# A change to a kernel

A Trainium2 kernel in raw Bass. Each change is traced through the code before it is run; then its result is given, and at the end why.

## The inputs

From the reference program:

~~~python
kernel_name = 'mk_prb_d1_jaxref_r8_7fc496'
~~~

The reference program's inputs, by name, type and shape:

~~~text
L0_attn_x: float32 [16, 256, 256]
L0_attn_Wq: float32 [256, 256]
L0_attn_Wkv: float32 [256, 64]
L0_attn_Wk: float32 [64, 256]
L0_attn_Wv: float32 [64, 256]
L0_attn_Wo: float32 [256, 256]
L0_ffn_gate_W_packed: int32 [2048, 128]
L0_ffn_gate_scales: float32 [2048, 8]
L0_ffn_up_W_packed: int32 [2048, 128]
L0_ffn_up_scales: float32 [2048, 8]
L0_ffn_down_W_packed: int32 [256, 1024]
L0_ffn_down_scales: float32 [256, 64]
~~~

## The kernel

This version passes the check below. Parts that the changes do not touch are left out, as marked.

~~~python
import numpy as np
import concourse.bass as bass
import concourse.mybir as mybir
from concourse.alu_op_type import AluOpType as ALU
from contextlib import ExitStack
ACT = mybir.ActivationFunctionType
F32, F16, U16, I32 = mybir.dt.float32, mybir.dt.float16, mybir.dt.uint16, mybir.dt.int32
P = 128
B, S, D = 16, 256, 256
H, HD = 16, 16
L = 64
WINDOW, PERSIST = 128, 16
MLP, BLOCK = 2048, 32
TT = S // P
KT = D // P
STEPS = 16
CHUNKS = MLP // (2 * P)
IN_FLIGHT = 2
PAIRS = H // 2
GROUPS = 4
EPS = 1e-5
UP = 256.0
# ... lines 23 to 28 stand in the diff
GELU_SLOPE = 0.7978845608028654
GATE, UPW, DOWNW = range(3)
CONSTANTS = 5
ZEROED = 9
def some(count):
    return not isinstance(count, int) or count > 0
def at_most(count, most):
    return min(count, most) if isinstance(count, int) else count
def layer(nc, x, wq, wkv, wk, wv, wo, packed, scales, out):
    ctx = ExitStack()
    with ctx:
        def sb(name, shape, dtype=F32):
            return ctx.enter_context(nc.sbuf_tensor(name, shape, dtype))
        def bank(name):
            return ctx.enter_context(nc.psum_tensor(name, [P, 512], F32))
        def sem(name):
            return ctx.enter_context(nc.semaphore(name))
# ... lines 46 to 60 left out
        A_WQ, A_WKV, A_WK, A_WV, A_WO, A_END = 0, 512, 768, 1024, 1280, 1792
        aw = sb("aw", [P, A_END])
# ... lines 63 to 74 left out
        m16 = sb("m16", [P, 2, 2, 4], F16)
        m_rows = sb("m_rows", [16, P], F16)
# ... lines 77 to 83 stand in the diff
        inter = sb("inter", [P, 2, S])
        i_hi = sb("i_hi", [P, 4, S], F16)
        i_lo = sb("i_lo", [P, 4, S], F16)
        ffn = sb("ffn", [P, TT * D])
# ... lines 88 to 101 stand in the diff
        mb = bank("mb")
        o_ps = bank("o_ps")
        s_late = bank("s_late")
        t_early = bank("t_early")
# ... lines 106 to 114 stand in the diff
        passed = sem("passed")
        x_loaded, res_loaded = sem("x_loaded"), sem("res_loaded")
        bn_done, aggr_done, stats_ready = sem("bn_done"), sem("aggr_done"), sem("stats_ready")
        rstd_done, xn_ready = sem("rstd_done"), sem("xn_ready")
        x_transposed, x_hi_done, x_split = sem("x_transposed"), sem("x_hi_done"), sem("x_split")
        lat_done, lat_hi_done, lat_split = sem("lat_done"), sem("lat_hi_done"), sem("lat_split")
        q_done, q_hi_done, q_split = sem("q_done"), sem("q_hi_done"), sem("q_split")
        k_done, k_hi_done, k_split = sem("k_done"), sem("k_hi_done"), sem("k_split")
        v_done, v_stored = sem("v_done"), sem("v_stored")
        q_rows_stored, k_rows_stored = sem("q_rows_stored"), sem("k_rows_stored")
        s_loaded, t_loaded = sem("s_loaded"), sem("t_loaded")
        s_early_done, s_late_done = sem("s_early_done"), sem("s_late_done")
        max_early, max_late = sem("max_early"), sem("max_late")
        m_hi_done, m_split, m_turned = sem("m_hi_done"), sem("m_split"), sem("m_turned")
        m_copied, m_loaded = sem("m_copied"), sem("m_loaded")
        t_late_done, t_early_done = sem("t_late_done"), sem("t_early_done")
        clip_late, clip_early, exp_done = sem("clip_late"), sem("clip_early"), sem("exp_done")
# ... lines 132 to 138 stand in the diff
        i_hi_done, i_split, down_done = sem("i_hi_done"), sem("i_split"), sem("down_done")
        ffn_done, out_ready, out_stored = sem("ffn_done"), sem("out_ready"), sem("out_stored")
        def alone(eng):
            eng.sem_inc(passed, 1)
# ... lines 143 to 148 left out
        def late_pair(b, i):
            return (b, (i - 7) // 2) if i >= 7 else (b - 1, (i + 9) // 2)
# ... lines 151 to 154 left out
        def exists(b, first, last_batch):
            return not isinstance(b, int) or first <= b <= last_batch
        block = ctx.enter_context(nc.Block())
        @block.sync
        def _(sp):
            def load_tokens(b):
                if some(b):
                    sp.wait_ge(xn_ready, TT * b)
                    alone(sp)
                sp.dma_start(x_in[:, :, :], x_tok[b]).then_inc(x_loaded, 16)
            def load_residual(b):
                if some(b):
                    sp.wait_ge(ffn_done, b)
                    alone(sp)
                sp.dma_start(x_res[:, :, :], x_tok[b]).then_inc(res_loaded, 16)
            def store_queries(b, par):
                sp.wait_ge(q_split, b + 1)
                rows = q_dram[par].rearrange("t p c s -> p t c s")
                sp.dma_start(rows[:, :, 0:2, :], q_pieces[:, :, :, :]).then_inc(q_rows_stored, 16)
                sp.dma_start(rows[:, :, 2, :], q_pieces[:, :, 0, :]).then_inc(q_rows_stored, 16)
            def store_keys(b, par):
                sp.wait_ge(k_split, b + 1)
                rows = k_dram[par].rearrange("t p c s -> p t c s")
                sp.dma_start(rows[:, :, 0, :], k_pieces[:, :, 0, :]).then_inc(k_rows_stored, 16)
                sp.dma_start(rows[:, :, 1:3, :], k_pieces[:, :, :, :]).then_inc(k_rows_stored, 16)
            def rows_of(dram, par):
# ... lines 181 to 191 stand in the diff
                sp.dma_start(q_pair[:, par].rearrange("p t g s -> p (t g) s"), both(q_dram, par)).then_inc(s_loaded, 16)
                sp.wait_ge(k_rows_stored, 32 * (b + 1))
# ... lines 194 to 200 stand in the diff
                if u == 0:
                    sp.wait_ge(t_loaded, 16 * LOADS * (b + 1))
                    alone(sp)
                sp.wait_ge(m_copied, GROUPS * b + u + 1)
                alone(sp)
                t, g = u // 2, 2 * (u % 2)
# ... lines 207 to 250 stand in the diff
            sp.dma_start(aw[:, A_WQ:A_WKV].rearrange("p (t n) -> p t n", t=KT),
                         wq.rearrange("(p t) n -> p t n", t=KT)).then_inc(aw_loaded[0], 16)
            def load_chunk(c):
                if c >= IN_FLIGHT:
                    sp.wait_ge(w_float[c - IN_FLIGHT], 1)
                sp.dma_start(pk[:, c % IN_FLIGHT, :], packed[:, c, :]).then_inc(pk_loaded[c], 16)
                sp.dma_start(sc[:, c % IN_FLIGHT, :],
                             scales[:, c:c + 1, :].to_broadcast([P // 16, 16, 3 * S])).then_inc(pk_loaded[c], 16)
            load_chunk(0)
            for c0, w in ((A_WK, wk), (A_WV, wv)):
                sp.dma_start(aw[:, c0:c0 + D], w.rearrange("(c l) n -> c l n", c=1).to_broadcast([2, L, D])).then_inc(aw_loaded[1], 16)
            load_chunk(1)
            sp.wait_ge(rows_ready, 2)
# ... lines 264 to 295 stand in the diff
                                        wf[:, c % 2].rearrange("p a n -> p (a n)"),
                                        w_hi[:, c].rearrange("p a m n -> p (a m n)"), ALU.subtract).then_inc(w_ready, 1)
            def inverse_deviation(b):
                pool.wait_ge(stats_ready, 2 * (b + 1))
                nc.gpsimd.tensor_tensor(rstd[:, :], ve[:, :], minus_half[:, :], ALU.pow).then_inc(rstd_done, 1)
            def norm_tokens(b, t):
# ... lines 302 to 304 left out
                alone(pool)
                nc.gpsimd.tensor_scalar(xn[:, t, :], x_in[:, t, :], nm[:, t:t + 1], rstd[:, t:t + 1],
                                        ALU.add, ALU.mult).then_inc(xn_ready, 1)
            def intermediate_lo(n, i):
# ... lines 309 to 314 stand in the diff
                both = pT[:, p % 4, 0:4, :]
                nc.gpsimd.affine_select(out=both, in_=both, compare_op=ALU.is_ge, fill=0.0, base=0,
                                        pattern=[[0, 4], [1, P]], channel_multiplier=-1)
            def cut_window(b, p):
                raw, cut = pT[:, p % 4, 4:6, :], pT[:, p % 4, 6:8, :]
                nc.gpsimd.affine_select(out=cut, in_=raw, compare_op=ALU.is_ge, fill=0.0, base=WINDOW - P - 1,
                                        pattern=[[0, 2], [-1, P]], channel_multiplier=1).then_inc(banded, 1)
                pool.wait_ge(banded, PAIRS * b + p + 1)
                alone(pool)
                nc.gpsimd.tensor_copy(pT[0:PERSIST, p % 4, 6:8, :], pT[0:PERSIST, p % 4, 4:6, :]).then_inc(masked, 1)
# ... lines 325 to 347 stand in the diff
                for i in range(STEPS):
                    slot(b, i, first, last, tail)
# ... lines 350 to 367 left out
            for o in range(2):
                pool.wait_ge(zeroed, 1 + 4 * o)
                rows = slice(64 * (1 - o), 64 * (1 - o) + 64)
                for z in (kz, qz):
                    for par in range(2):
# ... lines 373 to 385 stand in the diff
        def _(act):
            def hi_piece(dst, src, scale, done):
                nc.scalar.activation(dst, src, ACT.Copy, scale=scale).then_inc(done, 1)
            def weights_hi(c):
                act.wait_ge(w_float[c], 1)
# ... lines 391 to 394 left out
            def tokens_hi(b, par):
                act.wait_ge(x_transposed, b + 1)
                hi_piece(xT_hi[:, par], mb[:, :].rearrange("p (t s) -> p t s", t=KT), 1.0, x_hi_done)
            def latent_hi(b):
                if some(b):
                    act.wait_ge(v_done, b)
                act.wait_ge(lat_done, b + 1)
                hi_piece(lat[:, :], mb[:, 0:S], DOWN, lat_hi_done)
            def queries_hi(b):
                if some(b):
                    act.wait_ge(q_rows_stored, 32 * b)
                act.wait_ge(q_done, b + 1)
                hi_piece(q_pieces[:, :, 0, :], mb[:, :].rearrange("p (t s) -> p t s", t=2), DOWN, q_hi_done)
            def keys_hi(b):
                if some(b):
                    act.wait_ge(k_rows_stored, 32 * b)
                act.wait_ge(k_done, b + 1)
                hi_piece(k_pieces[:, :, 0, :], mb[:, :].rearrange("p (t s) -> p t s", t=2), DOWN, k_hi_done)
            def values_store(b, par):
                if some(GROUPS * (b - 1)):
                    act.wait_ge(pv_done, GROUPS * (b - 1))
# ... lines 416 to 422 stand in the diff
                    act.wait_ge(pv_done, 4 * b + p // 2 - 1)
                act.wait_ge(t_late_done, a + 1)
                nc.scalar.activation(to[:, 2:4, :], st[:, S:2 * S].rearrange("p (o s) -> p o s", o=2), ACT.Relu,
                                     scale=-1.0 / HD ** 0.5).then_inc(clip_late, 1)
                act.wait_ge(t_early_done, a + 1)
# ... lines 428 to 436 stand in the diff
                    act.wait_ge(m_loaded, 16 * MOVES * m)
                act.wait_ge(m_turned, m + 1)
                nc.scalar.activation(m_rows[:, :], o_ps[0:16, S:S + P // 2].bitcast(F16), ACT.Copy).then_inc(m_copied, 1)
            def copy_values(b, u):
                if some(2 * b + u // 2):
# ... lines 442 to 450 stand in the diff
                                     scale=GELU_CUBE ** 0.5 * MLP_DOWN).then_inc(sq_done, 1)
            def tanhs(n, i):
                if some(n - 1):
                    act.wait_ge(i_split, n - 1)
                act.wait_ge(poly_done, n + 1)
                nc.scalar.activation(inter[:, i % 2, :], poly[:, i % 2, :], ACT.Tanh, scale=GELU_SLOPE * MLP_DOWN).then_inc(th_done, 1)
            def intermediate_hi(n, i):
                if some(n - 3):
                    act.wait_ge(down_done, n - 3)
                act.wait_ge(inter_done, n + 1)
                hi_piece(i_hi[:, i % 4, :], inter[:, i % 2, :], 1.0, i_hi_done)
            def slot(b, par, i, first, last, tail):
                n = STEPS * b + i
                before = (i - 1) % STEPS
                if i % 4 == 0:
# ... lines 466 to 494 stand in the diff
                if first and i % 2 == 1 and i // 2 + 2 < CHUNKS:
# ... lines 496 to 498 left out
            def period(b, par, first=False, last=False, tail=False):
                for i in range(STEPS):
                    slot(b, par, i, first, last, tail)
# ... lines 502 to 507 left out
            queries_hi(0)
            keys_hi(0)
            weights_hi(0)
            act.wait_ge(zeroed, 1)
# ... lines 512 to 557 stand in the diff
                nc.vector.scalar_tensor_tensor(out=dst, in0=src, scalar=scale, in1=hi,
                                               op0=ALU.mult, op1=ALU.subtract).then_inc(done, 1)
# ... lines 560 to 562 left out
            def stats(b):
                dve.wait_ge(x_loaded, 16 * (b + 1))
                for t in range(TT):
                    op = nc.vector.bn_stats(bn[:, t, :], x_in[:, t, :])
                op.then_inc(bn_done, 1)
            def moments(b):
# ... lines 569 to 576 left out
            def tokens_lo(b, par):
                dve.wait_ge(x_hi_done, b + 1)
                lo_piece(xT_lo[:, par], mb[:, :].rearrange("p (t s) -> p t s", t=KT), xT_hi[:, par], 1.0, x_split)
            def latent_lo(b):
                dve.wait_ge(lat_hi_done, b + 1)
                lo_piece(lat[L:P, :], mb[L:P, 0:S], lat[L:P, :], DOWN, lat_split)
            def queries_lo(b):
                dve.wait_ge(q_hi_done, b + 1)
                lo_piece(q_pieces[:, :, 1, :], mb[:, :].rearrange("p (t s) -> p t s", t=2), q_pieces[:, :, 0, :], DOWN, q_split)
            def keys_lo(b):
                dve.wait_ge(k_hi_done, b + 1)
                lo_piece(k_pieces[:, :, 1, :], mb[:, :].rearrange("p (t s) -> p t s", t=2), k_pieces[:, :, 0, :], DOWN, k_split)
            def smallest(at, scores, masks, done, b, p):
                u, second = divmod(p, 2)
                for o in range(2):
                    width = scores.shape[1] // 2
                    op = nc.vector.tensor_tensor_reduce(out=unused[:, o, 0:width], in0=scores[:, width * o:width * o + width], in1=masks,
                                                        scale=-1.0 / MAX_UNIT, scalar=3e38, op0=ALU.add, op1=ALU.min,
# ... lines 595 to 600 left out
            def maxima_late(b, p):
                dve.wait_ge(s_late_done, PAIRS * b + p + 1)
                alone(dve)
                smallest(1, s_late[:, :], mask[:, P:3 * P], max_late, b, p)
            def split_maxima(b, u):
                m = GROUPS * b + u
                if some(m):
                    dve.wait_ge(m_turned, m)
                dve.wait_ge(max_early, 2 * m + 2)
                dve.wait_ge(max_late, 2 * m + 2)
# ... lines 611 to 625 stand in the diff
                                               in1=x_res[:, :, :].rearrange("p t d -> p (t d)"),
                                               op0=ALU.mult, op1=ALU.add).then_inc(ffn_done, 1)
            def add_attention(b):
                if some(16 * b):
                    dve.wait_ge(out_stored, 16 * b)
                dve.wait_ge(wo_done, b + 1)
                dve.wait_ge(ffn_done, b + 1)
                nc.vector.scalar_tensor_tensor(out=o_sb[:, :], in0=mb[:, :], scalar=DOWN, in1=ffn[:, :],
                                               op0=ALU.mult, op1=ALU.add).then_inc(out_ready, 1)
# ... lines 635 to 638 left out
            def twice_gelu(n, i):
                dve.wait_ge(th_done, n + 1)
                nc.vector.scalar_tensor_tensor(out=inter[:, i % 2, :], in0=inter[:, i % 2, :], scalar=1.0,
                                               in1=gu[i % 2][:, 0:S], op0=ALU.add, op1=ALU.mult).then_inc(gelu_done, 1)
            def gated(n, i):
# ... lines 644 to 646 left out
                nc.vector.scalar_tensor_tensor(out=inter[:, i % 2, :], in0=inter[:, i % 2, :], scalar=0.5 * MLP_DOWN * MLP_DOWN,
                                               in1=gu[i % 2][:, S:2 * S], op0=ALU.mult, op1=ALU.mult).then_inc(inter_done, 1)
            def slot(b, par, i, first, last, tail):
# ... lines 650 to 718 stand in the diff
                for i in range(STEPS):
                    slot(b, par, i, first, last, tail)
# ... lines 721 to 755 stand in the diff
                for j, (w, m) in enumerate(terms):
# ... lines 757 to 764 left out
            def aws(c0, c1):
# ... lines 766 to 773 stand in the diff
                op.then_inc(x_transposed, 1)
            def latent(b, par):
                pe.wait_ge(x_split, b + 1)
                product(mb[:, 0:S], [p for t in range(KT) for p in
                                     pieces(aws(A_WKV + P * t, A_WKV + P * t + P), xT(par, t))]).then_inc(lat_done, 1)
            def queries(b, par):
# ... lines 780 to 785 left out
            def keys(b):
# ... lines 787 to 791 left out
            def values(b):
                pe.wait_ge(k_split, b + 1)
# ... lines 794 to 803 stand in the diff
                    tokens = slice(P * tt, P * tt + P)
                    op = product(mb[:, D * tt:D * tt + D],
                                 [p for t in range(2) for p in
                                  pieces((o_hi[:, t, tokens], o_lo[:, t, tokens]), aws(A_WO + D * t, A_WO + D * t + D))])
# ... lines 808 to 887 left out
            def slot(b, par, i, first, last, tail):
                if i % 2 == 0 and not tail:
                    scores(b, par, i // 2)
                if i % 2 == 1:
                    pair = late_pair(b, i)
# ... lines 893 to 901 left out
                if i % 4 == 0:
                    group = maxima_of(b, i)
                    if exists(group[0], 0, B - 1):
                        turn_maxima(*group)
                if i % 4 == 3:
                    group = values_of(b, i)
# ... lines 908 to 925 stand in the diff
            pe.wait_ge(const_ready, 1)
            transpose_tokens(0)
            pe.wait_ge(aw_ready, 1)
            latent(0, 0)
            queries(0, 0)
            pe.wait_ge(aw_ready, 2)
            keys(0)
            values(0)
# ... lines 934 to 944 stand in the diff
    from concourse.bass_utils import run_bass_kernel_spmd as _run
    a = {k.removeprefix("L0_"): _np.asarray(v) for k, v in inputs.items()}
    def by_byte(w):
        return w.reshape(CHUNKS, P, 2, -1).transpose(3, 0, 2, 1).reshape(-1, CHUNKS, 2 * P)
# ... lines 949 to 962 left out
~~~

## The check

Each version is built for the chip and then run in the instruction-level simulator with its race detector on. The run must end, and the outputs must be finite and agree with the reference within bounds. A version can fail by a data race, a semaphore race, a deadlock, NaN or inf, wrong values, a read of memory that it has not written, or a refusal by the build. The simulator fills memory that was never written with NaN and refuses most reads of bytes that still belong to an earlier tile.

## Change 1, to the kernel above

~~~diff
--- before.py
+++ after.py
@@ -23,6 +23,7 @@
 DOWN = 1.0 / UP
 MLP_UP = 64.0
 MLP_DOWN = 1.0 / MLP_UP
+VALUE_UP = 2.0 ** 14 * MLP_UP
 MASKED = -1e30
 MAX_UNIT = 256.0
 GELU_CUBE = 0.044715
@@ -77,7 +78,8 @@
         pT = sb("pT", [P, 4, 8, P])
         o_raw = sb("o_raw", [P, 2, S])
         o_dense = aw[:, 0:2 * S].rearrange("p (t s) -> p t s", t=2)
-        s_dense = aw[:, 2 * S:4 * S].rearrange("p (t s) -> p t s", t=2)
+        r_dense = aw[:, 2 * S:4 * S].rearrange("p (t s) -> p t s", t=2)
+        sums = sb("sums", [P, 2, HD])
         o_hi = sb("o_hi", [P, 2, S], F16)
         o_lo = sb("o_lo", [P, 2, S], F16)
         poly = sb("poly", [P, 2, S])
@@ -88,14 +90,14 @@
         o_sb = sb("o_sb", [P, TT * D])
         pk = sb("pk", [P, IN_FLIGHT, 3 * S], I32)
         sc = sb("sc", [P, IN_FLIGHT, 3 * S])
-        code = sb("code", [P, 2, 3 * S], U16)
-        sign = sb("sign", [P, 2, 2, 3 * S], U16)
-        low = sb("low", [P, 2, 3 * S], F16)
+        moved = sb("moved", [P, 2, 3 * S], I32)
+        value = sb("value", [P, 2, 3 * S], U16)
         wf = sb("wf", [P, 2, 2, 3 * S])
         w_hi = sb("w_hi", [P, CHUNKS, 2, 3, S], F16)
         w_lo = sb("w_lo", [P, CHUNKS, 2, 3, S], F16)
         q_dram = nc.dram_tensor("q_rows", [2, 2, P, 4, S], F16, kind="Internal").ap()
         k_dram = nc.dram_tensor("k_rows", [2, 2, P, 4, S], F16, kind="Internal").ap()
+        r_dram = nc.dram_tensor("r_rows", [2, 8, S], F32, kind="Internal").ap()
         o_dram = nc.dram_tensor("o_rows", [2, 2, P, S], F32, kind="Internal").ap()
         gu = [bank("gu0"), bank("gu1")]
         acc = bank("acc")
@@ -106,9 +108,9 @@
         st = bank("st")
         aw_loaded, aw_hi_done, aw_ready = [sem(f"aw_loaded{lot}") for lot in range(3)], sem("aw_hi_done"), sem("aw_ready")
         pk_loaded = [sem(f"pk_loaded{c}") for c in range(CHUNKS)]
-        decode = sem("decode")
+        decode, value_ready = sem("decode"), sem("value_ready")
         w_float = [sem(f"w_float{c}") for c in range(CHUNKS)]
-        w_signed, w_hi_done, w_ready = sem("w_signed"), sem("w_hi_done"), sem("w_ready")
+        w_hi_done, w_ready = sem("w_hi_done"), sem("w_ready")
         const_step, const_ready, rows_ready = sem("const_step"), sem("const_ready"), sem("rows_ready")
         zeroed = sem("zeroed")
         fixed_stored = sem("fixed_stored")
@@ -132,7 +134,8 @@
         banded, masked = sem("banded"), sem("masked")
         pv_done, o_copied = sem("pv_done"), sem("o_copied")
         o_stored, o_loaded = sem("o_stored"), sem("o_loaded")
-        recip_done, o_normed = sem("recip_done"), sem("o_normed")
+        sums_loaded, recip_done = sem("sums_loaded"), sem("recip_done")
+        r_stored, r_loaded, o_normed = sem("r_stored"), sem("r_loaded"), sem("o_normed")
         o_hi_done, o_split, wo_done = sem("o_hi_done"), sem("o_split"), sem("wo_done")
         gu_done, sq_done, poly_done = sem("gu_done"), sem("sq_done"), sem("poly_done")
         th_done, gelu_done, inter_done = sem("th_done"), sem("gelu_done"), sem("inter_done")
@@ -181,11 +184,9 @@
                 return dram[par].rearrange("t (g o d) c s -> o (d c) (t g) s", o=2, d=HD)
             def both(dram, par):
                 return dram[par].rearrange("t (g o d) c s -> (o d c) (t g) s", o=2, d=HD)
-            def load_pairs(b, par):
+            def load_scores_rows(b, par):
                 if some(b - 1):
                     sp.wait_ge(s_late_done, PAIRS * (b - 1))
-                    alone(sp)
-                    sp.wait_ge(t_early_done, PAIRS * (b - 1))
                     alone(sp)
                 sp.wait_ge(q_rows_stored, 32 * (b + 1))
                 alone(sp)
@@ -194,7 +195,12 @@
                 alone(sp)
                 for o in range(2):
                     sp.dma_start(kz[64 * o:64 * o + 64, par, o].rearrange("p t g s -> p (t g) s"), rows_of(k_dram, par)[o]).then_inc(s_loaded, 16)
+            def load_turned_keys(b, par):
+                if some(b - 1):
+                    sp.wait_ge(t_early_done, PAIRS * (b - 1))
+                    alone(sp)
                 sp.dma_start(k_pair[:, par].rearrange("p t g s -> p (t g) s"), both(k_dram, par)).then_inc(t_loaded, 16)
+            def load_turned_queries(b, par):
                 for o in range(2):
                     sp.dma_start(qz[64 * o:64 * o + 64, par, o].rearrange("p t g s -> p (t g) s"), rows_of(q_dram, par)[o]).then_inc(t_loaded, 16)
             def move_maxima(b, par, u):
@@ -207,44 +213,77 @@
                 for o in range(2):
                     sp.dma_start(qz[64 * o + 3:64 * o + 8:4, par, o, t, g:g + 2, :],
                                  m_rows[8 * o:8 * o + 8, :]).then_inc(m_loaded, 16)
-            def move_values(b, t):
-                tile = 2 * b + t
-                sp.wait_ge(o_copied, 2 * tile + 2)
+            def store_values(b, t):
+                sp.wait_ge(o_copied, 4 * b + 2 * t + 2)
                 alone(sp)
                 sp.dma_start(o_dram[t].rearrange("u p s -> p u s"), o_raw[:, :, :]).then_inc(o_stored, 16)
-                sp.wait_ge(o_stored, 16 * (tile + 1))
+            def load_values(b, t):
+                sp.wait_ge(o_stored, 16 * (2 * b + t + 1))
                 alone(sp)
-                if some(b):
-                    sp.wait_ge(o_split, b)
-                alone(sp)
+                one = o_dram[t].rearrange("u (c two d) (j e) -> two d (u c) j e", two=2, d=HD, e=HD)[1, 0]
+                sp.dma_start(sums[:, t, :], one).then_inc(sums_loaded, 16)
                 parts = o_dram[t].rearrange("u (c two d) s -> two (u c) d s", two=2, d=HD)
                 sp.dma_start(o_dense[:, t], parts[0]).then_inc(o_loaded, 16)
-                sp.dma_start(s_dense[:, t], parts[1]).then_inc(o_loaded, 16)
+            def store_reciprocals(b, t):
+                sp.wait_ge(recip_done, 2 * b + t + 1)
+                alone(sp)
+                sp.dma_start(r_dram[t].rearrange("h (j e) -> (h j) e", e=HD), sums[:, t, :]).then_inc(r_stored, 16)
+            def load_reciprocals(b, t):
+                sp.wait_ge(r_stored, 16 * (2 * b + t + 1))
+                alone(sp)
+                sp.dma_start(r_dense[:, t], r_dram[t].rearrange("(h one) s -> h one s", one=1).to_broadcast([8, HD, S])).then_inc(r_loaded, 16)
             def store_out(b):
                 sp.wait_ge(out_ready, b + 1)
                 alone(sp)
                 sp.dma_start(out_tok[b], o_sb[:, :].rearrange("p (t d) -> p t d", t=TT)).then_inc(out_stored, 16)
-            def turn(b, par):
-                if exists(b + 1, 0, B - 1):
-                    load_tokens(b + 1)
-                if exists(b - 1, 0, B - 1):
-                    load_residual(b - 1)
-                    move_maxima(b - 1, 1 - par, 0)
-                if exists(b - 2, 0, B - 1):
-                    move_values(b - 2, 1)
-                if exists(b - 1, 0, B - 1):
-                    move_maxima(b - 1, 1 - par, 1)
-                if exists(b, 1, B - 1):
-                    store_queries(b, par)
-                    store_keys(b, par)
-                    load_pairs(b, par)
-                if exists(b - 1, 0, B - 1):
-                    move_maxima(b - 1, 1 - par, 2)
+            def period(b, par, first=False):
+                before, here, after = exists(b - 1, 0, B - 1), exists(b, 0, B - 1), exists(b + 1, 0, B - 1)
+                if before:
+                    store_values(b - 1, 0)
+                    move_maxima(b - 1, 1 - par, 3)
+                    load_values(b - 1, 0)
+                if first:
+                    load_chunk(4)
                 if exists(b - 2, 0, B - 1):
                     store_out(b - 2)
-                if exists(b - 1, 0, B - 1):
-                    move_values(b - 1, 0)
-                    move_maxima(b - 1, 1 - par, 3)
+                if here:
+                    load_residual(b)
+                if exists(b + 2, 0, B - 1):
+                    load_tokens(b + 2)
+                if first:
+                    load_chunk(5)
+                if before:
+                    store_reciprocals(b - 1, 0)
+                if first:
+                    load_chunk(6)
+                if here:
+                    move_maxima(b, par, 0)
+                if before:
+                    load_reciprocals(b - 1, 0)
+                if after:
+                    store_queries(b + 1, 1 - par)
+                if first:
+                    load_chunk(7)
+                if before:
+                    store_values(b - 1, 1)
+                if here:
+                    move_maxima(b, par, 1)
+                if after:
+                    store_keys(b + 1, 1 - par)
+                if before:
+                    load_values(b - 1, 1)
+                if after:
+                    load_scores_rows(b + 1, 1 - par)
+                if before:
+                    store_reciprocals(b - 1, 1)
+                if after:
+                    load_turned_keys(b + 1, 1 - par)
+                if before:
+                    load_reciprocals(b - 1, 1)
+                if after:
+                    load_turned_queries(b + 1, 1 - par)
+                if here:
+                    move_maxima(b, par, 2)
             load_tokens(0)
             sp.dma_start(aw[:, A_WKV:A_WK].rearrange("p (t c n) -> p t c n", t=KT, c=2),
                          wkv.rearrange("(p t c) n -> p t c n", t=KT, c=1).to_broadcast([P, KT, 2, L])).then_inc(aw_loaded[0], 16)
@@ -264,32 +303,27 @@
             for dram, row in ((q_dram, 0), (k_dram, 1)):
                 for par in range(2):
                     sp.dma_start(dram[par].rearrange("t p c s -> p t c s")[:, :, 3, :], fixed[:, row, :].rearrange("p (t s) -> p t s", t=2)).then_inc(fixed_stored, 16)
+            load_tokens(1)
             load_chunk(2)
             store_queries(0, 0)
             store_keys(0, 0)
-            turn(0, 0)
             sp.wait_ge(fixed_stored, 64)
-            load_pairs(0, 0)
+            load_scores_rows(0, 0)
+            load_turned_keys(0, 0)
+            load_turned_queries(0, 0)
             sp.dma_start(aw[:, A_WO:A_END].rearrange("p (t n) -> p t n", t=2),
                          wo.rearrange("(t p) n -> p t n", t=2)).then_inc(aw_loaded[2], 16)
-            for c in range(3, CHUNKS):
-                load_chunk(c)
-            turn(1, 1)
+            load_chunk(3)
+            period(0, 0, first=True)
+            period(1, 1)
             with sp.Fori(0, (B - 4) // 2) as it:
-                turn(2 * it + 2, 0)
-                turn(2 * it + 3, 1)
+                period(2 * it + 2, 0)
+                period(2 * it + 3, 1)
             for b in range(B - 2, B + 2):
-                turn(b, b % 2)
+                period(b, b % 2)
             sp.wait_ge(out_stored, 16 * B)
         @block.gpsimd
         def _(pool):
-            def scaled(c):
-                if c >= 2:
-                    pool.wait_ge(w_ready, c - 1)
-                pool.wait_ge(w_signed, c + 1)
-                nc.gpsimd.tensor_tensor(wf[:, c % 2], sign[:, c % 2].bitcast(F16),
-                                        sc[:, c % IN_FLIGHT:c % IN_FLIGHT + 1, :].to_broadcast([P, 2, 3 * S]),
-                                        ALU.mult).then_inc(w_float[c], 1)
             def weights_lo(c):
                 pool.wait_ge(w_hi_done, c + 1)
                 nc.gpsimd.tensor_tensor(w_lo[:, c].rearrange("p a m n -> p (a m n)"),
@@ -309,6 +343,13 @@
                 pool.wait_ge(i_hi_done, n + 1)
                 nc.gpsimd.tensor_tensor(i_lo[:, i % 4, :], inter[:, i % 2, :], i_hi[:, i % 4, :],
                                         ALU.subtract).then_inc(i_split, 1)
+            def normalize(b, t):
+                pool.wait_ge(o_loaded, 16 * (2 * b + t + 1))
+                pool.wait_ge(r_loaded, 16 * (2 * b + t + 1))
+                nc.gpsimd.tensor_tensor(o_dense[:, t], o_dense[:, t], r_dense[:, t], ALU.mult).then_inc(o_normed, 1)
+            def attention_lo(b, t):
+                pool.wait_ge(o_hi_done, 2 * b + t + 1)
+                nc.gpsimd.tensor_tensor(o_lo[:, t], o_dense[:, t], o_hi[:, t], ALU.subtract).then_inc(o_split, 1)
             def cut_diagonal(b, p):
                 pool.wait_ge(exp_done, PAIRS * b + p + 1)
                 alone(pool)
@@ -325,23 +366,29 @@
             def slot(b, i, first, last, tail):
                 n = STEPS * b + i
                 before = (i - 1) % STEPS
-                if i % 2 == 0:
-                    pair = late_pair(b, i - 1) if i else (b - 1, 4)
-                    if exists(pair[0], 0, B - 1):
-                        cut_window(*pair)
+                pair = late_pair(b, i - 1) if i else (b - 1, 4)
+                cut = i % 2 == 0 and exists(pair[0], 0, B - 1)
+                if cut:
+                    cut_diagonal(*pair)
                 if not (first and i == 0) and (not tail or i == 0):
                     intermediate_lo(n - 1, before)
-                if i % 2 == 1:
-                    pair = late_pair(b, i)
-                    if exists(pair[0], 0, B - 1):
-                        cut_diagonal(*pair)
-                if first and i % 2 == 1 and i // 2 + 3 < CHUNKS:
-                    scaled(i // 2 + 3)
-                if not (last or tail):
-                    if i == 0:
-                        inverse_deviation(b + 1)
-                    if i in (1, 2):
-                        norm_tokens(b + 1, i - 1)
+                if cut:
+                    cut_window(*pair)
+                if not first:
+                    if i in (7, 14):
+                        normalize(b - 1, i // 14)
+                    if i in (9, 15):
+                        attention_lo(b - 1, i // 15)
+                if first and i == 0:
+                    inverse_deviation(1)
+                    norm_tokens(1, 0)
+                if i == 0 and exists(b + 1, 0, B - 1):
+                    norm_tokens(b + 1, 1)
+                if exists(b + 2, 0, B - 1):
+                    if i == 14:
+                        inverse_deviation(b + 2)
+                    if i == 15:
+                        norm_tokens(b + 2, 0)
                 if first and i % 2 == 0 and i > 0 and i // 2 + 1 < CHUNKS:
                     weights_lo(i // 2 + 1)
             def period(b, first=False, last=False, tail=False):
@@ -373,13 +420,13 @@
                         nc.gpsimd.memset(z[rows, par, o].rearrange("p t g s -> p (t g s)").bitcast(F32), 0.0).then_inc(zeroed, 1)
             pool.wait_ge(zeroed, ZEROED)
             weights_lo(0)
-            scaled(1)
             weights_lo(1)
-            scaled(2)
             period(0, first=True)
-            with pool.Fori(0, (B - 2) // 2) as it:
-                period(2 * it + 1)
+            period(1)
+            with pool.Fori(0, (B - 4) // 2) as it:
                 period(2 * it + 2)
+                period(2 * it + 3)
+            period(B - 2)
             period(B - 1, last=True)
             period(B, tail=True)
         @block.scalar
@@ -416,7 +463,7 @@
                 act.wait_ge(v_done, b + 1)
                 for t in range(TT):
                     hi_piece(v_one[:, par, t, :, 0:HD], mb[:, D * t:D * t + D].rearrange("p (h d) -> p h d", d=HD), DOWN, v_stored)
-            def exponentials(b, p):
+            def clip(b, p):
                 a = PAIRS * b + p
                 to = pT[:, p % 4]
                 if some(a // 2 - 1 if isinstance(b, int) else b):
@@ -428,9 +475,11 @@
                 nc.scalar.activation(to.rearrange("p (t four) s -> p t four s", t=2)[:, :, 0:2, :].rearrange("p t o s -> p o t s"),
                                      t_early[:, :].rearrange("p (o t s) -> p o t s", o=2, t=2), ACT.Relu,
                                      scale=-1.0 / HD ** 0.5).then_inc(clip_early, 1)
+            def exponentials(b, p):
+                a = PAIRS * b + p
                 act.wait_ge(clip_late, a + 1)
                 act.wait_ge(clip_early, a + 1)
-                nc.scalar.activation(to[:, 0:6, :], to[:, 0:6, :], ACT.Exp, scale=-1.0).then_inc(exp_done, 1)
+                nc.scalar.activation(pT[:, p % 4, 0:6, :], pT[:, p % 4, 0:6, :], ACT.Exp, scale=-1.0).then_inc(exp_done, 1)
             def copy_maxima(b, u):
                 m = GROUPS * b + u
                 if some(m):
@@ -442,9 +491,9 @@
                     act.wait_ge(o_stored, 16 * (2 * b + u // 2))
                 act.wait_ge(pv_done, GROUPS * b + u + 1)
                 nc.scalar.activation(o_raw[:, u % 2, :], o_ps[:, 0:S], ACT.Copy).then_inc(o_copied, 1)
-            def attention_hi(b):
-                act.wait_ge(o_normed, b + 1)
-                hi_piece(o_hi[:, :, :], o_dense[:, :, :], 1.0, o_hi_done)
+            def attention_hi(b, t):
+                act.wait_ge(o_normed, 2 * b + t + 1)
+                hi_piece(o_hi[:, t], o_dense[:, t], 1.0, o_hi_done)
             def squares(n, i):
                 act.wait_ge(gu_done, n + 1)
                 nc.scalar.activation(poly[:, i % 2, :], gu[i % 2][:, 0:S], ACT.Square,
@@ -466,29 +515,31 @@
                     group = values_of(b, i - 1) if i else (b - 1, 1)
                     if exists(group[0], 0, B - 1):
                         copy_values(*group)
-                if i % 2 == 1:
-                    pair = late_pair(b, i)
-                    if exists(pair[0], 0, B - 1):
-                        exponentials(*pair)
-                if not (first and i == 0) and (not tail or i == 0):
-                    intermediate_hi(n - 1, before)
                 if i % 4 == 1:
                     group = maxima_of(b, i - 1)
                     if exists(group[0], 0, B - 1):
                         copy_maxima(*group)
+                pair = late_pair(b, i - 1 + i % 2) if i else (b - 1, 4)
+                if exists(pair[0], 0, B - 1):
+                    if i % 2 == 1:
+                        clip(*pair)
+                    else:
+                        exponentials(*pair)
+                if not (first and i == 0) and (not tail or i == 0):
+                    intermediate_hi(n - 1, before)
                 if not (last or tail):
+                    if i == 3:
+                        tokens_hi(b + 1, 1 - par)
                     if i == 5:
-                        tokens_hi(b + 1, 1 - par)
+                        latent_hi(b + 1)
                     if i == 7:
-                        latent_hi(b + 1)
+                        queries_hi(b + 1)
                     if i == 9:
-                        queries_hi(b + 1)
+                        keys_hi(b + 1)
                     if i == 11:
-                        keys_hi(b + 1)
-                    if i == 13:
                         values_store(b + 1, 1 - par)
-                if i == 12 and not first:
-                    attention_hi(b - 1)
+                if i in (8, 15) and not first:
+                    attention_hi(b - 1, i // 15)
                 if not tail:
                     squares(n, i)
                     tanhs(n, i)
@@ -512,46 +563,32 @@
             values_store(0, 0)
             weights_hi(1)
             period(0, 0, first=True)
-            with act.Fori(0, (B - 2) // 2) as it:
-                period(2 * it + 1, 1)
+            period(1, 1)
+            with act.Fori(0, (B - 4) // 2) as it:
                 period(2 * it + 2, 0)
+                period(2 * it + 3, 1)
+            period(B - 2, 0)
             period(B - 1, 1, last=True)
             period(B, 0, tail=True)
         @block.vector
         def _(dve):
-            code_all = code[:, :, :].rearrange("p a n -> p (a n)")
-            low_all = low[:, :, :].rearrange("p a n -> p (a n)")
-            DECODE_STEPS = 5
-            def sign_all(c):
-                return sign[:, c % 2].rearrange("p a n -> p (a n)")
-            def extract(c):
+            def shifted(c):
                 dve.wait_ge(pk_loaded[c], 16 * 2)
-                byte = pk[:, c % IN_FLIGHT, :].bitcast(U16).rearrange("p (n two) -> p n two", two=2)[:, :, 0]
-                for nibble, shift in ((0, 9), (1, 5)):
-                    op = nc.vector.tensor_scalar(code[:, nibble, :], byte, shift, 0x1E00, ALU.logical_shift_left, ALU.bitwise_and)
+                for nibble, left in ((0, 28), (1, 24)):
+                    op = nc.vector.tensor_scalar(moved[:, nibble, :], pk[:, c % IN_FLIGHT, :], left, 3,
+                                                 ALU.logical_shift_left, ALU.arith_shift_right)
                 op.then_inc(decode, 1)
-            def signs(c):
-                if c >= 2:
-                    dve.wait_ge(w_float[c - 2], 1)
-                dve.wait_ge(decode, DECODE_STEPS * c + 1)
-                nc.vector.tensor_scalar(sign_all(c), code_all, 0x1000, 3, ALU.bitwise_and, ALU.logical_shift_left).then_inc(decode, 1)
-            def magnitudes(c):
-                dve.wait_ge(decode, DECODE_STEPS * c + 2)
-                nc.vector.tensor_scalar(code_all, code_all, 0x0E00, 0x5000, ALU.bitwise_and, ALU.bitwise_or).then_inc(decode, 1)
-            def corrections(c):
-                dve.wait_ge(decode, DECODE_STEPS * c + 3)
-                nc.vector.tensor_scalar(low_all, code_all.bitcast(F16), -64.0, 0.0, ALU.add, ALU.min).then_inc(decode, 1)
-            def corrected(c):
-                dve.wait_ge(decode, DECODE_STEPS * c + 4)
-                nc.vector.tensor_tensor(low_all, low_all, code_all.bitcast(F16), ALU.add).then_inc(decode, 1)
-            def signed(c):
-                dve.wait_ge(decode, DECODE_STEPS * c + 5)
-                nc.vector.tensor_tensor(sign_all(c), sign_all(c), low_all.bitcast(U16), ALU.bitwise_xor).then_inc(w_signed, 1)
+            def valued(c):
+                if c:
+                    dve.wait_ge(w_float[c - 1], 1)
+                dve.wait_ge(decode, c + 1)
+                upper = moved[:, :, :].bitcast(U16).rearrange("p a (n two) -> p a n two", two=2)[:, :, :, 1]
+                nc.vector.tensor_scalar(value[:, :, :], upper, 0x8E00, None, ALU.bitwise_and).then_inc(value_ready, 1)
             def scaled(c):
                 if some(c - 1):
                     dve.wait_ge(w_ready, c - 1)
-                dve.wait_ge(w_signed, c + 1)
-                nc.vector.scalar_tensor_tensor(out=wf[:, c % 2], in0=sign[:, c % 2].bitcast(F16), scalar=1.0,
+                dve.wait_ge(value_ready, c + 1)
+                nc.vector.scalar_tensor_tensor(out=wf[:, c % 2], in0=value[:, :, :].bitcast(F16), scalar=VALUE_UP,
                                                in1=sc[:, c % IN_FLIGHT:c % IN_FLIGHT + 1, :].to_broadcast([P, 2, 3 * S]),
                                                op0=ALU.mult, op1=ALU.mult).then_inc(w_float[c], 1)
             def lo_piece(dst, src, hi, scale, done):
@@ -611,15 +648,12 @@
                 nc.vector.tensor_copy(m16[:, :, 0, :], nmax[:, u % 2]).then_inc(m_hi_done, 1)
                 dve.wait_ge(m_hi_done, m + 1)
                 lo_piece(m16[:, :, 1, :], nmax[:, u % 2], m16[:, :, 0, :], 1.0, m_split)
-            def normalize(b):
-                dve.wait_ge(o_loaded, 64 * (b + 1))
-                nc.vector.reciprocal(s_dense[:, :, :], s_dense[:, :, :]).then_inc(recip_done, 1)
-                dve.wait_ge(recip_done, b + 1)
-                nc.vector.tensor_tensor(o_dense[:, :, :], o_dense[:, :, :], s_dense[:, :, :], ALU.mult).then_inc(o_normed, 1)
-            def attention_lo(b):
-                dve.wait_ge(o_hi_done, b + 1)
-                lo_piece(o_lo[:, :, :], o_dense[:, :, :], o_hi[:, :, :], 1.0, o_split)
+            def reciprocals(b, t):
+                dve.wait_ge(sums_loaded, 16 * (2 * b + t + 1))
+                nc.vector.reciprocal(sums[:, t, :], sums[:, t, :]).then_inc(recip_done, 1)
             def add_ffn(b):
+                if some(b):
+                    dve.wait_ge(out_ready, b)
                 dve.wait_ge(down_done, STEPS * (b + 1))
                 dve.wait_ge(res_loaded, 16 * (b + 1))
                 nc.vector.scalar_tensor_tensor(out=ffn[:, :], in0=acc[:, :], scalar=MLP_DOWN,
@@ -650,69 +684,49 @@
                 n = STEPS * b + i
                 before = (i - 1) % STEPS
                 c = i // 2 + 3
-                begins = first and i % 2 == 0 and i > 0 and c < CHUNKS
-                ends = first and i % 2 == 1 and c < CHUNKS
-                unfinished = not (first and i == 0) and (not tail or i == 0)
-                if i == 2 and not first:
-                    add_ffn(b - 1)
                 if i % 4 == 0:
                     group = maxima_of(b, i)
                     if exists(group[0], 0, B - 1):
                         split_maxima(*group)
+                if not (first and i == 0) and (not tail or i == 0):
+                    twice_gelu(n - 1, before)
+                    gated(n - 1, before)
                 if not tail:
                     if i % 2 == 0:
                         maxima_early(b, i // 2)
                     else:
                         maxima_late(b, i // 2)
+                if i == 1 and exists(b - 2, 0, B - 1):
+                    add_attention(b - 2)
+                if i == 2 and not first:
+                    add_ffn(b - 1)
+                if i in (4, 11) and not first:
+                    reciprocals(b - 1, i // 11)
+                if not (last or tail):
+                    if i == 3:
+                        tokens_lo(b + 1, 1 - par)
+                    if i == 5:
+                        latent_lo(b + 1)
+                    if i == 7:
+                        queries_lo(b + 1)
+                    if i == 9:
+                        keys_lo(b + 1)
                 if first and i == 0:
-                    corrected(2)
-                if first and i == 1:
-                    extract(3)
-                if begins:
-                    extract(c)
-                if unfinished:
-                    twice_gelu(n - 1, before)
-                if first and i == 1:
-                    signs(3)
-                    magnitudes(3)
-                if begins:
-                    signs(c)
-                if ends and i > 1:
-                    corrected(c)
-                if i == 11 and not first:
-                    normalize(b - 1)
-                if unfinished:
-                    gated(n - 1, before)
-                if i == 12 and not first:
-                    attention_lo(b - 1)
-                if i == 15 and not first:
-                    add_attention(b - 1)
-                if not (last or tail):
-                    if i == 0:
-                        stats(b + 1)
-                        moments(b + 1)
-                    if i == 5:
-                        tokens_lo(b + 1, 1 - par)
-                    if i == 7:
-                        latent_lo(b + 1)
-                    if i == 9:
-                        queries_lo(b + 1)
-                    if i == 11:
-                        keys_lo(b + 1)
-                if first and i == 1:
-                    corrections(3)
-                if first and i == 0:
-                    signed(2)
-                if first and i == 1:
-                    corrected(3)
-                if begins:
-                    magnitudes(c)
-                if ends:
-                    signed(c)
+                    stats(1)
+                    moments(1)
+                if i == 14 and exists(b + 2, 0, B - 1):
+                    stats(b + 2)
+                    moments(b + 2)
                 if not tail:
                     polynomial(n, i)
-                if begins:
-                    corrections(c)
+                if first and c < CHUNKS:
+                    if i % 2 == 0:
+                        if i == 0:
+                            scaled(2)
+                        shifted(c)
+                        valued(c)
+                    else:
+                        scaled(c)
                 if first and i == STEPS - 2:
                     weights_of_attention(2, A_WO, A_END)
             def period(b, par, first=False, last=False, tail=False):
@@ -721,35 +735,29 @@
             stats(0)
             moments(0)
             weights_of_attention(0, 0, A_WK)
-            extract(0)
-            signs(0)
-            magnitudes(0)
+            shifted(0)
+            valued(0)
             tokens_lo(0, 0)
             weights_of_attention(1, A_WK, A_WO)
-            corrections(0)
-            corrected(0)
             latent_lo(0)
-            signed(0)
             queries_lo(0)
             keys_lo(0)
             scaled(0)
-            extract(1)
-            signs(1)
-            magnitudes(1)
-            corrections(1)
-            corrected(1)
-            signed(1)
-            extract(2)
-            signs(2)
-            magnitudes(2)
-            corrections(2)
+            shifted(1)
+            valued(1)
+            scaled(1)
+            shifted(2)
+            valued(2)
             dve.wait_ge(const_ready, CONSTANTS)
             period(0, 0, first=True)
-            with dve.Fori(0, (B - 2) // 2) as it:
-                period(2 * it + 1, 1)
+            period(1, 1)
+            with dve.Fori(0, (B - 4) // 2) as it:
                 period(2 * it + 2, 0)
+                period(2 * it + 3, 1)
+            period(B - 2, 0)
             period(B - 1, 1, last=True)
             period(B, 0, tail=True)
+            add_attention(B - 1)
         @block.tensor
         def _(pe):
             def product(out_, terms, begin=True, end=True, loose=False):
@@ -766,8 +774,10 @@
                 return aw_hi[:, c0:c1], aw_lo[:, c0:c1]
             def transpose_tokens(b):
                 pe.wait_ge(xn_ready, TT * (b + 1))
-                if some(b - 1):
-                    pe.wait_ge(ffn_done, b - 1)
+                if some(b):
+                    pe.wait_ge(v_stored, TT * b)
+                if some(b - 2):
+                    pe.wait_ge(out_ready, b - 2)
                 for t in range(KT):
                     for tt in range(TT):
                         op = nc.tensor.transpose(mb[:, S * t + P * tt:S * t + P * tt + P], xn[:, tt, t:D:KT], ident[:, :])
@@ -794,10 +804,10 @@
                 for tt in range(TT):
                     op = product(mb[:, D * tt:D * tt + D], [(lat[:, P * tt:P * tt + P], w) for w in aws(A_WV, A_WO)])
                 op.then_inc(v_done, 1)
-            def project(b, batches):
+            def project(b):
                 pe.wait_ge(aw_ready, 3)
-                pe.wait_ge(o_split, b + 1)
-                pe.wait_ge(v_stored, TT * batches)
+                pe.wait_ge(o_split, TT * (b + 1))
+                pe.wait_ge(v_stored, at_most(TT * (b + 3), TT * B))
                 if isinstance(b, int) and b == B - 1:
                     pe.wait_ge(out_ready, b)
                 for tt in range(TT):
@@ -908,18 +918,18 @@
                     if exists(group[0], 0, B - 1):
                         attend(group[0], par if i >= 11 else 1 - par, group[1])
                 if not (last or tail):
+                    if i == 2:
+                        transpose_tokens(b + 1)
                     if i == 4:
-                        transpose_tokens(b + 1)
+                        latent(b + 1, 1 - par)
                     if i == 6:
-                        latent(b + 1, 1 - par)
+                        queries(b + 1, 1 - par)
                     if i == 8:
-                        queries(b + 1, 1 - par)
+                        keys(b + 1)
                     if i == 10:
-                        keys(b + 1)
-                    if i == 12:
                         values(b + 1)
-                if i == 14 and not first:
-                    project(b - 1, at_most(b + 2, B))
+                if i == 0 and exists(b - 2, 0, B - 1):
+                    project(b - 2)
             def period(b, par, first=False, last=False, tail=False):
                 for i in range(STEPS):
                     slot(b, par, i, first, last, tail)
@@ -934,11 +944,14 @@
             pe.wait_ge(const_ready, CONSTANTS)
             pe.wait_ge(zeroed, ZEROED)
             period(0, 0, first=True)
-            with pe.Fori(0, (B - 2) // 2) as it:
-                period(2 * it + 1, 1)
+            period(1, 1)
+            with pe.Fori(0, (B - 4) // 2) as it:
                 period(2 * it + 2, 0)
+                period(2 * it + 3, 1)
+            period(B - 2, 0)
             period(B - 1, 1, last=True)
             period(B, 0, tail=True)
+            project(B - 1)
 def kernel(**inputs):
     import numpy as _np
     import concourse.bacc as _bacc
~~~

### Trace

1. The diff, in order.
 - Constants: adds `VALUE_UP`.
 - SBUF: `s_dense` becomes `r_dense`; `sums`, `moved`, `value` arrive; `code`, `sign`, `low` go. DRAM: `r_dram`.
 - Semaphores: `value_ready`, `sums_loaded`, `r_stored`, `r_loaded` added, `w_signed` removed.
 - Sync: `load_pairs` split in three, `move_values` split in four (its `o_split` wait goes), `turn` becomes `period`.
 - GpSimd: `scaled` removed; `normalize`, `attention_lo` added; cuts and norms moved.
 - Scalar: clip and exp split, `attention_hi` per t, projections earlier.
 - Vector: new decode, `reciprocals`, `out_ready` wait in `add_ffn`, reordered slots.
 - Tensor: new waits in `transpose_tokens`, a new `o_split` count in `project`, `project(b - 2)` at i=0, final `project(B - 1)`.

2. Decode bits. Left shift 28 puts the low nibble in bits 31..28, and arithmetic right 3 leaves the sign at 31 and the magnitude in 27..25. In the upper u16 these are bit 15 and bits 11..9, so mask 0x8E00 is right. As fp16, code e,m gives 2^(e-15)(1+m/2), and e=0 gives a subnormal m·2^-15. Times 2^14 this is the wanted value, and the further 64 matches the old 0x5000 base (2^(5+e)). Shift 24 leaves foreign bits at 8 and below, which are masked.

3. Decode buffers. `scaled(c-1)` waits `value_ready` >= c before `shifted(c)` rewrites `moved`. `valued(c)` waits `w_float[c - 1]` before rewriting `value`. `scaled(4)` at i=3 waits `w_ready` 3, given by `weights_lo(2)` at pool i=2. Loads 4, 5, 6, 7 wait for `scaled` 2, 3, 4, 5 (Vector i=0, 1, 3, 5), and `shifted` 4..7 come at i=2, 4, 6, 8. No cycle. SBUF shrinks: 12288 bytes removed per partition, 9344 added.

4. Sum and reciprocal layout. Row p = c·32+two·16+d; `[1, 0]` picks the first ones row, giving (u c)=8, j=16, e=16, so partition h·16+j of `sums`. `r_dram` receives head h, token 16j+e. The broadcast to [8,16,256] fills partition h·16+d, which matches `o_dense`. `load_reciprocals` waits `r_stored`, so bytes exist before they are read.

5. Tokens. `load_tokens(b+2)` in period b waits `xn_ready` 2(b+2), met by `norm_tokens(b+1,1)` at pool i=0. Period 0 supplies both norms of batch 1. The last batch is loaded in period 13. The inner waits of `moments` and `norm_tokens` are left out.

6. Bank `mb`. `project(b-2)` at i=0 waits `v_stored` 2(b+1), closing `values(b)` of the prior period. `transpose_tokens(b+1)` at i=2 waits `out_ready` b-1, which is `add_attention(b-2)` at Vector i=1. For `project(14)` in the tail no direct wait on `add_attention(13)` is printed, but `o_split` 30 descends from `recip_done` 30 of Vector i=11, later in the strict FIFO. `project(15)` waits `out_ready` 15.

7. `ffn`, `x_res`: `add_ffn(b-1)` waits `out_ready` b-1, and `load_residual(b)` waits `ffn_done` b. Both WAR hazards close.

8. Is `o_dense` overwritten while `attention_lo` reads it, now that the `o_split` wait is gone? `load_values(b-1,0)` follows `o_copied` 4b-2, whose `attend` needs masks made at pool i=14, after `attention_lo(b-2,0)` at i=9. The t=1 half needs masks of pool i=6, after i=15 of the period before. Covered.

9. Softmax order. By the steps at which the printed calls occur, pair 0 clips at i=7, exponentiates and cuts at i=8; pair 1 at 9 and 10; `attend` at 11. The `values_of` and `maxima_of` bodies are left out, but the `par if i >= 11` split fits groups at 11, 15, 3, 7. Maxima of group 2 come at i=13 and SP moves them at the end of the period, before pair 4 at i=15. No cycle appears.

10. Which increments can meet `pool.wait_ge(o_loaded, 16 * (2 * b + t + 1))`? Formerly one wait of 64(b+1) covered every load of a batch. Now each half has its own threshold on one counter, so half 1 must be issued only after half 0 has landed. The Trainium skill's DMA page warns that with two DMAs in flight on one semaphore, a wait can pass on increments of the later one.

11. Middle trip. Between `load_values(b-1,0)` and `load_values(b-1,1)` SP runs `move_maxima(b, par, 1)`, which waits for `m_copied` of Scalar i=9. Scalar i=8 has `attention_hi(b-1,0)`, which waits `o_normed`, and GpSimd gives that only after `o_loaded` and `r_loaded` of half 0. Both counters are ordered there. Half 1 to the next period's half 0: `attention_hi(b-1,1)` at Scalar i=15 precedes `copy_values` at i=0, whose `o_copied` SP awaits. Also ordered.

12. Tail, period 16 on SP: `here` and `after` are false, so `move_maxima(b, par, 1)` and `store_keys` drop out. What remains after `load_values(15,0)` is `store_out(14)`, `store_reciprocals(15,0)`, `load_reciprocals(15,0)`, `store_values(15,1)`, `load_values(15,1)`. Their waits are `out_ready` 15, `recip_done` 31, `r_stored` 16·31, `o_copied` 64, `o_stored` 16·32.

13. Does one of these imply that `o_loaded` reached 16·31? `recip_done` 31 follows `sums_loaded`, a different DMA. `o_copied` 64 is `copy_values(15,3)` at Scalar i=8, which stands at the head of the slot, before `attention_hi(15,0)` in the same slot. Its `pv_done` needs masks from pool i=6, while `normalize(15,0)` is at pool i=7. None of them passes the wait on `o_loaded`.

14. So SP may issue the second `o_loaded` DMA while the first is unobserved, and the pool wait for 496 can be met by a mix of increments of the two. `r_loaded` has the same gap: between its two loads SP waits `recip_done` 32 and `r_stored` 512, and Vector i=11 needs only `sums_loaded` 512. Sharing SP's queue does not help, as the skill's DMA page says completion is not FIFO per issuing engine.

15. Weighing. Decode, layout, banks and slot order close. The remaining fault lies in the last period, where dropping the maxima move and `store_keys` also drops the order between the two halves' loads. The forecast is a semaphore race on `o_loaded` (then `r_loaded`), reached after otherwise clean batches. A wide time gap in practice leaves some chance that it is not flagged.

Verdict before the run: it fails with a semaphore race (chance of passing: 30 in 100).

### Result

The version failed with a semaphore race.

~~~text
SemaphoreRace: SP (I-604) increments semaphore 175:o_loaded from 496 to 512 and is not ordered after Pool (I-1447)'s wait for it >= 496, which can be met by SP (I-588) (incremented it to 496) and also by this update: on hardware the wait may pass after either.
~~~

## Trying a fix

Step 14 found it: SP I-588 and I-604 are the o_loaded loads of `load_values(15, 0)` and `load_values(15, 1)`, and Pool I-1447 waits for 496. SP must observe the preceding `o_normed`, which orders both o_loaded and the same gap in r_loaded.

~~~diff
--- before.py
+++ after.py
@@ -219,4 +219,7 @@
                 sp.dma_start(o_dram[t].rearrange("u p s -> p u s"), o_raw[:, :, :]).then_inc(o_stored, 16)
             def load_values(b, t):
+                if some(2 * b + t):
+                    sp.wait_ge(o_normed, 2 * b + t)
+                    alone(sp)
                 sp.wait_ge(o_stored, 16 * (2 * b + t + 1))
                 alone(sp)
~~~

`normalize` waits for both counters before it increments `o_normed`, so each later load of either kind is ordered after the previous waits, in the tail too. The new wait could deadlock, but `load_reciprocals` of the preceding half always stands earlier on SP, and the middle trips already implied this order. A hidden fault in the moved slots or left-out lines is the main remaining risk; passing is likely. Chance of passing: 80 in 100.

The patched version passed the check.

The run confirms that the wait on `o_normed` removes the race on `o_loaded` and brings no deadlock; it was not run on a chip. That `r_loaded` was open rests on the code, as no message named it. The patch cures the fault. In period 16 it gives up overlap: the load of `sums[:, 1, :]` also waits for `normalize(15, 0)`, though only the later loads needed it. The wait could stand just before the `o_dense` load. The try said that SP must observe `o_normed`, which is stricter than the rule: SP could instead wait for `o_loaded` to reach `16 * (2 * b + t)` before the next `o_dense` load, and for `r_loaded` to reach the same count before the next `r_dense` load. That would order each later load after the increments that the earlier wait counted.

## Why change 1 failed

The deciding rule is in the message and in the Trainium skill's DMA page: with two DMAs in flight on one semaphore, a wait can pass on the later one's increments while earlier data is missing. Were both loads in flight at once, a chip could read a stale half; not run. The old kernel was protected because `normalize` waited for all of a batch's loads (`64 * (b + 1)`), and SP waited `o_split` before the next batch's loads.

The trace in hindsight. The forecast before the first run was right, by the true cause. Steps 12 and 13 decided it, and they hold. Steps 5 and 9 rested partly on left-out bodies, and step 11 on `maxima_of` for the slot of group 1. The result settles step 15's doubt whether the wide time gap would hide the race. The patched version closes the `r_loaded` gap of step 14 with the same `o_normed` wait, since `load_reciprocals` of a half follows its `load_values` on SP.

To carry over. When one wait for a whole batch of DMAs is split into thresholds per half on a shared semaphore, check that each later DMA is ordered after the earlier threshold's wait, or after the increments which that wait counts. Check this in the last period as well, where conditional work that happened to give the order drops out.
